# A change to a kernel

A Trainium2 kernel in Tile for eight cores. Each change is traced through the code before it is run; then its result is given, and at the end why.

## The inputs

From the reference program:

~~~python
kernel_name = 'mk_adaln_attn_ffn_d1_seqx_r8_fb44ea'
~~~

The reference program's inputs, by name, type and shape, before any split over the cores:

~~~text
x: bfloat16 [64, 32, 512]
cond_128: bfloat16 [64, 128]
fside_S_0: bfloat16 [32]
L0_cond_W0: bfloat16 [128, 128]
L0_cond_b0: bfloat16 [128]
L0_cond_W1: bfloat16 [128, 128]
L0_cond_b1: bfloat16 [128]
L0_cond_W2: bfloat16 [128, 8]
L0_cond_b2: bfloat16 [8]
L0_cond_weight: bfloat16 [8, 32, 32, 1]
L0_cond_bias_k: bfloat16 [8, 32]
L0_attn_Wq: bfloat16 [512, 512]
L0_attn_Wkv: bfloat16 [512, 32]
L0_attn_Wo: bfloat16 [512, 512]
L0_cond2_weight: bfloat16 [32, 8, 9]
L0_cond2_c_weight: bfloat16 [32, 128]
L0_ffn_W_org: bfloat16 [512, 512]
L0_ffn_lora_down: bfloat16 [8, 512, 64]
L0_ffn_lora_up: bfloat16 [8, 64, 512]
L0_ffn_lora_keys: bfloat16 [8, 128]
L0_ffn_Wq: bfloat16 [128, 512]
~~~

## The kernel

This version passes the check below.

~~~python
import ml_dtypes
import numpy as np
import concourse.bass as bass
from concourse import mybir
from concourse.libnrt import PhysicalAddress, logical_to_physical_core_id
from concourse.replica_groups import get_dma_mask_from_physical
BF = mybir.dt.bfloat16
FP = mybir.dt.float32
HF = mybir.dt.float16
ACTF = mybir.ActivationFunctionType
ALU = mybir.AluOpType
AX = mybir.AxisListType
ET = mybir.EngineType
def input_shard_spec():
    return {
        "x": (("core_a", "core_b", "hbm"), None, None),
        "cond_128": (("core_a", "core_b", "hbm"), None),
    }
def _const_tables():
    p = np.arange(128)
    a = np.zeros((128, 270), np.float32)
    a[:, 0:128] = np.eye(128)
    a[:, 128:132] = (p[:, None] // 32) == np.arange(4)[None, :]
    a[:, 132:136] = 0.25 * (((p[:, None] // 16) % 4) == np.arange(4)[None, :])
    a[:, 136:140] = ((p[:, None] % 32) // 8) == np.arange(4)[None, :]
    a[:, 140:142] = ((p[:, None] // 32) % 2) == np.arange(2)[None, :]
    a[:, 142:270] = (p[:, None] % 32) == (p[None, :] % 32)
    sel = np.zeros((8, 256), np.float32)
    for t in range(2):
        sel[:, 128 * t:128 + 128 * t] = np.arange(8)[:, None] == (4 * t + p[None, :] // 32)
    slopes = np.array([(2.0 ** (-0.25)) ** (i + 1) for i in range(32)], np.float32)
    q = np.arange(32)
    rel = (q[None, :] - q[:, None]).astype(np.float32)
    bias = slopes[None, :, None] * rel[:, None, :]
    bias = np.where((q[None, :] <= q[:, None])[:, None, :], bias, -1e30)
    hi = bias.astype(ml_dtypes.bfloat16)
    lo = np.where(bias > -1e29, bias - hi.astype(np.float32), 0.0)
    b = np.zeros((128, 512), np.float32)
    for j in range(2):
        hs = [8 * n + 4 * j + i for n in (0, 2, 1, 3) for i in range(4)]
        b[64 * j:64 * j + 32] = hi.astype(np.float32)[:, hs].reshape(32, 512)
        b[64 * j + 32:64 * j + 64] = lo[:, hs].reshape(32, 512)
    def split3(z):
        r = []
        for _ in range(3):
            w = z.astype(ml_dtypes.bfloat16).astype(np.float32)
            r.append(w)
            z = z - w
        return np.stack(r)
    c = np.zeros((70, 1152), np.float32)
    for gq in range(8):
        h = 8 * (0, 2, 1, 3)[gq % 4] + 4 * (gq // 4) + p // 32
        k = p % 32
        sl = slice(128 * gq, 128 * gq + 128)
        c[0:16, sl] = np.arange(16)[:, None] == (4 * (gq % 4) + p // 32)[None, :]
        c[32:64, sl] = q[:, None] == k[None, :]
        c[64:67, sl] = split3((slopes[h] * k).astype(np.float32))
        c[67:70, sl] = split3(-slopes[h])
    c[32:64, 1024:] = np.where(q[:, None] > (p % 32)[None, :], -1e30, 0.0)
    c[64:67, 1024:] = 1.0
    c[67:70, 1024:] = (p % 32)[None, :]
    return tuple(z.astype(ml_dtypes.bfloat16) for z in (a, b, sel, c))
def kernel(tc, ins, outs):
    nc = tc.nc
    v, s, g, t_, y_ = nc.vector, nc.scalar, nc.gpsimd, nc.tensor, nc.sync
    out = outs[0]
    ta, tb, ts, tl = _const_tables()
    ca_d = nc.inline_tensor(ta, name="const_a")
    cs_d = nc.inline_tensor(ts, name="const_s")
    cb_d = nc.inline_tensor(tb, name="const_b")
    cl_d = nc.inline_tensor(tl, name="const_l")
    with (
        tc.tile_pool(name="sb", bufs=1) as sb,
        tc.tile_pool(name="psum", bufs=1, space=bass.MemoryType.PSUM) as pp,
    ):
        def sbt(name, shape, dt=BF):
            return sb.tile(shape, dt, name=name, tag=name)
        def ps(t, shape=(128, 512), dt=FP):
            return pp.tile(list(shape), dt, name=f"w{t}", tag=f"w{t}", bufs=2)
        def ps2(t):
            return pp.tile([128, 512], FP, name=f"S{t}", tag=f"S{t}", bufs=2)
        def bc(ap, dim, n):
            a = ap.unsqueeze(dim)
            sh = list(a.shape)
            sh[dim] = n
            return a.broadcast_to(sh)
        recv = [[sbt(f"recv{k}{d}", [128, 4, 256]) for d in range(2)] for k in range(4)]
        osb = [sbt(f"osb{k}", [128, 256]) for k in range(4)]
        condT, cond = sbt("condT", [128, 8]), sbt("cond", [8, 128])
        W0, W1b, W2b = sbt("W0", [128, 128]), sbt("W1b", [128, 128]), sbt("W2b", [128, 8])
        W2, fs = sbt("W2", [128, 8], FP), sbt("fs", [32, 1])
        b0, b1, b2 = sbt("b0", [1, 128]), sbt("b1", [1, 128]), sbt("b2", [1, 8])
        ca, cb, csel = sbt("ca", [128, 270]), sbt("cb", [128, 512]), sbt("csel", [8, 256])
        cl = sbt("cl", [70, 1152])
        p32, p32c = sbt("p32", [32, 8, 33]), sbt("p32c", [32, 200])
        x = [sbt(f"x{t}", [128, 512]) for t in range(2)]
        Wq, Wkv, Wo = sbt("Wq", [128, 4, 512]), sbt("Wkv", [128, 4, 32]), sbt("Wo", [128, 4, 512])
        Worg, down, up = sbt("Worg", [128, 16, 128]), sbt("down", [128, 8, 4, 64]), sbt("up", [128, 4, 512])
        Wqf, keys = sbt("Wqf", [128, 512]), sbt("keys", [8, 128])
        ones = sbt("ones", [128, 128])
        xp = [sbt(f"xp{t}", [128, 520]) for t in range(2)]
        ysr = [sbt(f"ysr{t}", [128, 4, 4, 32]) for t in range(2)]
        xr = ins["x"].rearrange("(t b) s h -> t (b s) h", t=2)
        dum = sbt("dum", [128, 1], FP)
        v.memset(dum[:], 0.0)
        v.memset(ones[:], 1.0)
        s.activation(dum[:], dum[:], ACTF.Gelu)
        y_.dma_start(out=condT[:], in_=ins["cond_128"].rearrange("b d -> d b"))
        y_.dma_start(out=W0[:], in_=ins["L0_cond_W0"][:, :])
        y_.dma_start(out=b0[:], in_=ins["L0_cond_b0"][:].unsqueeze(0))
        y_.dma_start(out=W1b[:], in_=ins["L0_cond_W1"][:, :])
        y_.dma_start(out=b1[:], in_=ins["L0_cond_b1"][:].unsqueeze(0))
        y_.dma_start(out=p32[:, :, 0:32], in_=ins["L0_cond_weight"].rearrange("k o i one -> o k (i one)"))
        y_.dma_start(out=ca[:], in_=ca_d[:, :])
        y_.dma_start(out=x[0][:], in_=xr[0])
        y_.dma_start(out=Wkv[:], in_=ins["L0_attn_Wkv"].rearrange("(c p) n -> p c n", p=128))
        y_.dma_start(out=x[1][:], in_=xr[1])
        y_.dma_start(out=cb[:], in_=cb_d[:, :])
        y_.dma_start(out=Wq[:], in_=ins["L0_attn_Wq"].rearrange("(c p) n -> p c n", p=128))
        y_.dma_start(out=cl[:], in_=cl_d[:, :])
        wor = ins["L0_attn_Wo"].rearrange("(n m e) o -> n e m o", n=2, m=4)
        for n in range(2):
            y_.dma_start(out=Wo[64 * n:64 * n + 64], in_=wor[n])
        y_.dma_start(out=down[:].rearrange("p e c r -> p e (c r)"),
                     in_=ins["L0_ffn_lora_down"].rearrange("e (p c) r -> p e (c r)", c=4))
        y_.dma_start(out=Wqf[:], in_=ins["L0_ffn_Wq"][:, :])
        y_.dma_start(out=up[:], in_=ins["L0_ffn_lora_up"].rearrange("(ch e) r o -> (e r) ch o", e=2))
        wgr = ins["L0_ffn_W_org"].rearrange("(b i) (a j) -> a i b j", i=32, a=4)
        for a in range(4):
            y_.dma_start(out=Worg[32 * a:32 * a + 32], in_=wgr[a])
        g.dma_start(out=W2b[:], in_=ins["L0_cond_W2"][:, :])
        g.dma_start(out=p32[:, :, 32], in_=ins["L0_cond_bias_k"].rearrange("k o -> o k"))
        g.dma_start(out=b2[:], in_=ins["L0_cond_b2"][:].unsqueeze(0))
        g.dma_start(out=csel[:], in_=cs_d[:, :])
        g.dma_start(out=p32c[:, 0:72], in_=ins["L0_cond2_weight"].rearrange("o i t -> o (i t)"))
        g.dma_start(out=p32c[:, 72:200], in_=ins["L0_cond2_c_weight"][:, :])
        g.dma_start(out=fs[:], in_=ins["fside_S_0"][:].unsqueeze(1))
        g.dma_start(out=cond[:], in_=ins["cond_128"][:, :])
        ident = ca[:, 0:128]
        m4, m8, mg, m2 = ca[:, 128:132], ca[:, 132:136], ca[:, 136:140], ca[:, 140:142]
        ind = ca[:, 142:270]
        with (
            tc.collective(replica_groups=[list(range(8))], shared_outs=[r[:] for k in recv for r in k], sems=8) as cc,
            tc.manual_schedule(engines={ET.PE, ET.Activation, ET.DVE, ET.Pool}),
        ):
            S = [[ps2(t), ps2(t)] for t in range(2)]
            warm = S[1][0]
            def spin(n):
                for _ in range(2 * n):
                    t_.matmul(warm[:, 0:64], lhsT=ones[:], rhs=ones[:, 0:64], start=True, stop=True)
            spin(20)
            p1 = ps(0)
            t_.matmul(p1[:, 0:8], lhsT=W0[:], rhs=condT[:], start=True, stop=False)
            t_.matmul(p1[:, 0:8], lhsT=b0[:], rhs=ones[0:1, 0:8], start=False, stop=True)
            h1, h1h, h1l = sbt("h1", [128, 8], FP), sbt("h1h", [128, 8]), sbt("h1l", [128, 8])
            s.activation(h1h[:], p1[:, 0:8], ACTF.Gelu)
            s.activation(h1[:], p1[:, 0:8], ACTF.Gelu)
            v.tensor_tensor(h1l[:], h1[:], h1h[:], ALU.subtract)
            spin(6)
            p2 = ps(1)
            t_.matmul(p2[:, 0:8], lhsT=b1[:], rhs=ones[0:1, 0:8], start=True, stop=False)
            t_.matmul(p2[:, 0:8], lhsT=W1b[:], rhs=h1h[:], start=False, stop=False)
            t_.matmul(p2[:, 0:8], lhsT=W1b[:], rhs=h1l[:], start=False, stop=True)
            h2 = sbt("h2", [128, 8], FP)
            s.activation(h2[:], p2[:, 0:8], ACTF.Gelu)
            s.activation(dum[:], p2[:, 0:1], ACTF.Exp, scale=0.0)
            v.tensor_copy(W2[:], W2b[:])
            spin(4)
            p3 = ps(0)
            t_.matmul(p3[0:8, 0:8], lhsT=h2[:], rhs=W2[:], start=True, stop=False)
            spin(3)
            t_.matmul(p3[0:8, 0:8], lhsT=ones[0:1, 0:8], rhs=b2[:], start=False, stop=True)
            spin(2)
            prep = ps(1)
            t_.matmul(prep[:, 0:264], lhsT=ind[0:32], rhs=p32[:].rearrange("p k i -> p (k i)"), start=True, stop=True)
            lm = sbt("lm", [8, 1], FP)
            v.tensor_reduce(lm[:], p3[0:8, 0:8], AX.X, ALU.max, negate=True)
            spin(5)
            att16, ls, lr16 = sbt("att16", [8, 8], HF), sbt("ls", [8, 1], FP), sbt("lr16", [8, 1], HF)
            s.activation(att16[:], p3[0:8, 0:8], ACTF.Exp, bias=lm[:], accum_out=ls[:])
            prm = sbt("prm", [128, 8, 33])
            v.tensor_copy(prm[:].rearrange("p k i -> p (k i)"), prep[:, 0:264])
            with nc.allow_low_precision("softmax denominators in fp16, like the weights they scale"):
                v.reciprocal(lr16[:], ls[:])
            patt = ps(0)
            for t in range(2):
                t_.matmul(patt[:, 8 * t:8 * t + 8], lhsT=csel[:, 128 * t:128 * t + 128], rhs=att16[:],
                          start=True, stop=True)
            plr = ps(1)
            for t in range(2):
                t_.matmul(plr[:, t:t + 1], lhsT=csel[:, 128 * t:128 * t + 128], rhs=lr16[:],
                          start=True, stop=True)
            spin(6)
            pm = ps(1)
            t_.matmul(pm[:, 0:200], lhsT=ind[0:32], rhs=p32c[:], start=True, stop=True)
            prm2 = sbt("prm2", [128, 200])
            s.copy(prm2[:], pm[:, 0:200])
            for t in range(2):
                for hf in range(2):
                    t_.matmul(S[t][hf][:], lhsT=ind[64 * hf:64 * hf + 64],
                              rhs=cb[64 * hf:64 * hf + 64], start=True, stop=True, skip_group_check=True)
            aggT, dagb = [], []
            attc = sbt("attc", [128, 18], FP)
            lrs = attc[:, 16:18]
            E = sbt("convE", [128, 9, 4, 8])
            wv = prm2[:, 0:72].rearrange("p (i t) -> p t i", i=8)
            m4r = sbt("m4r", [128, 2, 4], FP)
            for t in range(2):
                tmp = sbt(f"aggtmp{t}", [128, 8, 33], FP)
                if t == 0:
                    v.tensor_tensor(tmp[:], prm[:], bc(patt[:, 0:8], 2, 33), ALU.mult)
                    v.tensor_copy(attc[:, 0:16], patt[:, 0:16])
                    v.tensor_copy(lrs, plr[:, 0:2])
                else:
                    g.tensor_tensor(tmp[:], prm[:], bc(attc[:, 8:16], 2, 33), ALU.mult)
                    g.tensor_tensor(E[:], bc(wv, 2, 4), bc(bc(mg, 1, 9), 3, 8), ALU.mult)
                agg = sbt(f"agg{t}", [128, 33], FP)
                v.tensor_reduce(agg[:], tmp[:].rearrange("p k i -> p i k"), AX.X, ALU.add)
                if t == 0:
                    v.tensor_tensor(m4r[:], bc(m4, 1, 2), bc(lrs, 2, 4), ALU.mult)
                agt = sbt(f"agt{t}", [128, 32], FP)
                v.transpose(agt[:], agg[:, 0:32])
                ags = sbt(f"ags{t}", [128, 1], FP)
                v.tensor_tensor(ags[:], agg[:, 32:33], lrs[:, t:t + 1], ALU.mult)
                ab = sbt(f"aggT{t}", [128, 4, 32], HF)
                v.tensor_tensor(ab[:], bc(agt[:], 1, 4), bc(m4r[:, t, :], 2, 32), ALU.mult)
                aggT.append(ab)
                db = sbt(f"dagb{t}", [128, 128], HF)
                s.activation(db[:], ident, ACTF.Copy, scale=ags[:])
                dagb.append(db)
            WkR = sbt("WkR", [128, 4, 128])
            for c in range(4):
                g.tensor_copy(WkR[:, c, :].rearrange("p (h d) -> p h d", h=8), bc(Wkv[:, c, 0:16], 1, 8))
            Rm = [[sbt(f"Rm{t}{j}", [70, 128]) for j in range(2)] for t in range(2)]
            Vb = [sbt(f"Vb{t}", [128, 4, 68]) for t in range(2)]
            ETr, Wc = sbt("convET", [128, 9, 32]), sbt("Wc", [128, 9, 66])
            wsum = sbt("wsum", [128, 9], FP)
            g.dma_start(out=keys[:], in_=ins["L0_ffn_lora_keys"][:, :])
            for t in range(2):
                g.tensor_copy(Vb[t][:, :, 64:68], bc(m4, 1, 4))
                g.memset(xp[t][:, 0:4], 0.0)
                g.memset(xp[t][:, 516:520], 0.0)
            for t in range(2):
                for j in range(2):
                    g.tensor_copy(Rm[t][j][:], cl[:, 1024:1152])
            st = [dict(), dict()]
            def stage_a(t):
                cT = sbt(f"cT{t}", [128, 4, 128], HF)
                for j in range(2):
                    pcT = ps(t)
                    for k in range(2):
                        c = 2 * j + k
                        t_.matmul(pcT[:, 128 * k:128 * k + 128], lhsT=x[t][:, c * 128:(c + 1) * 128],
                                  rhs=aggT[t][:].rearrange("p b o -> p (b o)"),
                                  start=(k == 0), stop=True, skip_group_check=True)
                    t_.matmul(pcT[:, 0:256].rearrange("p (c n) -> p c n", c=2), lhsT=ones[:], rhs=bc(dagb[t][:], 1, 2),
                              start=False, stop=True, skip_group_check=True)
                    (s.copy, v.tensor_copy)[j](cT[:, 2 * j:2 * j + 2].rearrange("p c n -> p (c n)"), pcT[:, 0:256])
                st[t]["cT"] = cT
            def stage_kv(t):
                cT = st[t]["cT"]
                pkv = ps(t)
                for c in range(4):
                    t_.matmul(pkv[:, 0:128], lhsT=WkR[:, c, :], rhs=cT[:, c, :],
                              start=(c == 0), stop=(c == 3))
                for c in range(4):
                    t_.matmul(pkv[:, 128:144], lhsT=cT[:, c, :], rhs=Wkv[:, c, 16:32], start=(c == 0), stop=(c == 3))
                Kb = sbt(f"Kb{t}", [128, 4, 4, 32], HF)
                Vp = sbt(f"Vp{t}", [128, 16], HF)
                Ve = sbt(f"Ve{t}", [128, 4, 16], HF)
                v.tensor_tensor(Kb[:], bc(pkv[:, 0:128].rearrange("p (b k) -> p b k", b=4), 2, 4),
                                bc(bc(m8, 1, 4), 3, 32), ALU.mult)
                v.tensor_copy(Vp[:], pkv[:, 128:144])
                g.tensor_tensor(Ve[:], bc(Vp[:], 1, 4), bc(m4, 2, 16), ALU.mult)
                st[t].update(Ve=Ve, Kb=Kb)
            def stage_q(t, j):
                cT = st[t]["cT"]
                if j == 0:
                    st[t]["qT"] = sbt(f"qT{t}", [128, 4, 128], HF)
                pq, qT = ps(t), st[t]["qT"]
                for i in range(2):
                    n = j + 2 * i
                    for c in range(4):
                        t_.matmul(pq[:, i * 128:(i + 1) * 128], lhsT=Wq[:, c, n * 128:(n + 1) * 128],
                                  rhs=cT[:, c, :], start=(c == 0), stop=(c == 3))
                s.copy(qT[:, 2 * j:2 * j + 2].rearrange("p c n -> p (c n)"), pq[:, 0:256])
            def stage_v(part):
                if part == 0:
                    pv = st[0]["pv"] = ps(1)
                    for t in range(2):
                        t_.matmul(pv[:, 64 * t:64 * t + 64], lhsT=ind,
                                  rhs=st[t]["Ve"][:].rearrange("p b d -> p (b d)"), start=True, stop=True)
                else:
                    Vr = sbt("Vr", [128, 2, 4, 16], HF)
                    s.copy(Vr[:].rearrange("p t b d -> p (t b d)"), st[0]["pv"][:, 0:128])
                    for t in range(2):
                        g.tensor_tensor(Vb[t][:, :, 0:64].rearrange("p b (h d) -> p b h d", h=4), bc(Vr[:, t], 2, 4),
                                        bc(bc(m4, 1, 4), 3, 16), ALU.mult)
            def stage_s(t):
                qT, Kb = st[t]["qT"], st[t]["Kb"]
                for n in range(4):
                    for hf in range(2):
                        for b in range(4):
                            t_.matmul(S[t][hf][32 * b:32 * b + 32, n * 128:n * 128 + 128],
                                      lhsT=qT[64 * hf:64 * hf + 64, n, 32 * b:32 * b + 32],
                                      rhs=Kb[64 * hf:64 * hf + 64, b].rearrange("p h k -> p (h k)"),
                                      start=False, stop=True, skip_group_check=True)
            def stage_stq(t):
                qT, Kb = st[t]["qT"], st[t]["Kb"]
                ST = [ps(t), ps(t)]
                for b in range(4):
                    for j in range(2):
                        t_.matmul(ST[j][:].rearrange("p (n q) -> p n q", n=4)[:, :, 32 * b:32 * b + 32],
                                  lhsT=Kb[64 * j:64 * j + 64, b].rearrange("p h k -> p (h k)"),
                                  rhs=qT[64 * j:64 * j + 64, :, 32 * b:32 * b + 32],
                                  start=(b == 0), stop=True, skip_group_check=True)
                st[t]["ST"] = ST
                st[t]["AT"] = [sbt(f"AT{t}{j}", [128, 4, 128]) for j in range(2)]
            def stage_max(t, j):
                mx = sbt(f"mx{t}{j}", [128, 16])
                s3 = S[t][j][:].rearrange("p (h k) -> p h k", h=16)
                with nc.allow_low_precision("row max rounded to bf16"):
                    v.tensor_reduce(mx[:], s3, AX.X, ALU.max, negate=True)
                st[t][f"mx{j}"] = mx
            def stage_mt(t, j):
                mx = st[t][f"mx{j}"]
                pm = S[t][j][:, 0:64].bitcast(BF)
                t_.transpose(pm[0:16, 0:128], mx[:], ident)
                (v.tensor_copy if (t, j) == (1, 0) else s.copy)(Rm[t][j][0:16, :], pm[0:16, 0:128])
            def stage_ep(t, j):
                ST = st[t]["ST"][j]
                for k in range(4):
                    gq = 4 * j + k
                    t_.matmul(ST[:, 128 * k:128 * k + 128], lhsT=cl[:, 128 * gq:128 * gq + 128], rhs=Rm[t][j][:],
                              start=False, stop=True, skip_group_check=True)
            def stage_ea(t, j):
                s.activation(st[t]["AT"][j][:].rearrange("p g n -> p (g n)"), st[t]["ST"][j][:], ACTF.Exp)
            def stage_av(t, j):
                AT = st[t]["AT"][j]
                if j == 0:
                    st[t]["pO"] = [None, None]
                    st[t]["oT"] = sbt(f"oT{t}", [128, 4, 128])
                pO = st[t]["pO"][j] = ps2(t)
                for k in range(4):
                    for b in range(4):
                        t_.matmul(pO[32 * b:32 * b + 32, 68 * k:68 * k + 68],
                                  lhsT=AT[:, k, 32 * b:32 * b + 32], rhs=Vb[t][:, b, :],
                                  start=True, stop=True, skip_group_check=True)
            def stage_n(t, j):
                po = st[t]["pO"][j][:, 0:272].rearrange("p (g n) -> p g n", g=4)
                rD = sbt(f"rD{t}{j}", [128, 4, 4], FP)
                v.reciprocal(rD[:], po[:, :, 64:68])
                on = sbt(f"on{t}{j}", [128, 256])
                v.tensor_tensor(on[:].rearrange("p (g h d) -> p g h d", g=4, h=4),
                                po[:, :, 0:64].rearrange("p g (h d) -> p g h d", h=4), bc(rD[:], 3, 16), ALU.mult)
                st[t][f"on{j}"] = on
            def stage_ot(t, j):
                on, oT = st[t][f"on{j}"], st[t]["oT"]
                pt = ps(0, (128, 1024), BF)
                for k in range(2):
                    t_.transpose(pt[:, 128 * k:128 * k + 128], on[:, 128 * k:128 * k + 128], ident)
                s.copy(oT[:, j::2], pt[:, 0:256].rearrange("p (c n) -> p c n", c=2))
            def stage_o(t, j):
                oT = st[t]["oT"]
                if j == 0:
                    st[t]["px"] = ps2(t)
                px = st[t]["px"]
                for c in (j, j + 2):
                    t_.matmul(px[:], lhsT=oT[:, c, :], rhs=Wo[:, c, :], start=(c == 0), stop=(c == 3))
                if j == 1:
                    v.tensor_tensor(xp[t][:, 4:516], px[:], x[t][:], ALU.add)
            def stage_conv(t, cs_):
                if cs_[0] == 0:
                    st[t].update(yT=sbt(f"yT{t}", [128, 4, 128]), py=[ps2(t), ps2(t)])
                yT, py = st[t]["yT"], st[t]["py"]
                for c in cs_:
                    for tt in range(-1, 9):
                        for r in range(2):
                            rs = slice(64 * r, 64 * r + 64)
                            o = py[r][:, 66 * c:66 * c + 66]
                            if tt < 0:
                                t_.matmul(o, lhsT=ones[rs, :], rhs=dctx[t][rs, :], start=True, stop=False)
                            else:
                                t_.matmul(o, lhsT=xp[t][rs, c + tt:c + tt + 509:4], rhs=Wc[rs, tt, :],
                                          start=False, stop=(tt == 8))
                for r in range(2 if cs_[-1] == 3 else 0):
                    pv = py[r][:, 0:264].rearrange("p (c n) -> p c n", c=4)
                    s.copy(ysr[t][:, :, 2 * r:2 * r + 2, 0], pv[:, :, 64:66])
                    s.copy(yT[:, :, 64 * r:64 * r + 64], pv[:, :, 0:64])
            def stage_pc(t):
                co = st[t]["co"]
                pC = ps(1 - t)
                for c in range(4):
                    t_.matmul(pC[:, 4 * c:4 * c + 4], lhsT=co[:, 2 * c:2 * c + 2, :].rearrange("p e r -> p (e r)"),
                              rhs=ident[:, 0:128:32], start=True, stop=True)
                Cc = sbt(f"Cc{t}", [128, 16], FP)
                v.tensor_copy(Cc[:], pC[:, 0:16])
                st[t]["Cc"] = Cc
            def stage_router(t):
                pl = ps(1)
                for c in range(4):
                    t_.matmul(pl[:, 0:8], lhsT=ysr[t][:, c].rearrange("p b o -> p (b o)"), rhs=G[:, c, :],
                              start=(c == 0), stop=(c == 3))
                st[t]["pl"] = pl
            def stage_rs(t):
                pl = st[t]["pl"]
                rm = sbt(f"rm{t}", [128, 1], FP)
                v.tensor_reduce(rm[:], pl[:, 0:8], AX.X, ALU.max, negate=True)
                re = sbt(f"re{t}", [128, 8], FP)
                rsum = sbt(f"rsum{t}", [128, 1], FP)
                s.activation(re[:], pl[:, 0:8], ACTF.Exp, bias=rm[:], accum_out=rsum[:])
                rr = sbt(f"rr{t}", [128, 1], FP)
                v.reciprocal(rr[:], rsum[:])
                st[t].update(re=re, rr=rr)
            def stage_co(t):
                re, rr = st[t]["re"], st[t]["rr"]
                co = sbt(f"co{t}", [128, 8, 64])
                v.tensor_scalar(co[:], bc(re[:], 2, 64), rr[:], None, ALU.mult)
                st[t]["co"] = co
            def stage_h(t):
                yT = st[t]["yT"]
                ph = st[t]["ph"] = [ps(t), ps(t)]
                for n in range(4):
                    for c in range(4):
                        t_.matmul(ph[n // 2][:, (n % 2) * 128:(n % 2 + 1) * 128],
                                  lhsT=downc[:, c, n * 128:(n + 1) * 128], rhs=yT[:, c, :],
                                  start=(c == 0), stop=(c == 3))
            def stage_hs(t):
                ph, Cc = st[t]["ph"], st[t]["Cc"]
                hs = st[t]["hs"] = [sbt(f"hs{t}{i}", [128, 2, 128]) for i in range(2)]
                for i in range(2):
                    v.tensor_tensor(hs[i][:].rearrange("p c (b n) -> p (c b) n", b=4),
                                    ph[i][:, 0:256].rearrange("p (cb n) -> p cb n", n=32),
                                    bc(Cc[:, 8 * i:8 * i + 8], 2, 32), ALU.mult)
            def stage_base(t, ks):
                yT, w = st[t]["yT"], 256 >> t
                for k in ks:
                    po = st[t].setdefault("po", {})[k] = ps2((t + k // 2) % 2)
                    for c in range(4):
                        t_.matmul(po[:, 0:w], lhsT=yT[:, c, :], rhs=WoT[:, c, w * k:w * k + w],
                                  start=(c == 0), stop=(c == 3))
            def stage_out(t, ks):
                hs, w = st[t]["hs"], 256 >> t
                for k in ks:
                    po = st[t]["po"][k]
                    for c in range(4):
                        t_.matmul(po[:, 0:w], lhsT=hs[c // 2][:, c % 2, :], rhs=up[:, c, w * k:w * k + w],
                                  start=False, stop=True, skip_group_check=True)
                    o, h = (k, 0) if t == 0 else (2 + k // 2, 128 * (k % 2))
                    v.tensor_tensor(osb[o][:, h:h + w], po[:, 0:w], xp[t][:, 4 + w * k:4 + w * k + w], ALU.add)
            def send(pieces, first):
                for arm in tc.SwitchCoreId([ET.Pool], n=128):
                    r = arm.logical % 8
                    root = logical_to_physical_core_id(arm.logical - r, arm.pa.node_id)
                    rpa = PhysicalAddress.from_phys(root)
                    for k, cols in pieces:
                        if r != 0:
                            cc.remote_dma(recv[k][r // 4][:, r % 4, cols], osb[k][:, cols], pid=rpa.pnc,
                                          routing_id=rpa.rid,
                                          dma_engine_mask=get_dma_mask_from_physical(arm.pa.phys, root),
                                          remote_sem=cc.sems[2 * k + r // 4])
                    if r == 0:
                        if first:
                            cc.wait_entry_barrier(synchronizes=[])
                        for k in sorted({k for k, _ in pieces}):
                            n = sum(kk == k for kk, _ in pieces)
                            for d in range(2):
                                tot = sum(
                                    bin(get_dma_mask_from_physical(
                                        logical_to_physical_core_id(arm.logical + q, arm.pa.node_id),
                                        arm.pa.phys)).count("1")
                                    for q in range(4 * d + (d == 0), 4 * d + 4))
                                cc.wait_inc(cc.sems[2 * k + d], n * tot, acquire=[recv[k][d][:]])
            cj = [sbt(f"cj{t}", [128, 128], FP) for t in range(2)]
            dctx = [sbt(f"dctx{t}", [128, 66]) for t in range(2)]
            cs = [sbt(f"cs{t}", [128, 1], FP) for t in range(2)]
            def prep_conv_b():
                v.transpose(ETr[:].rearrange("p t o -> p (t o)"), E[:].rearrange("p t a b -> p (t a b)"))
            def prep_conv_c():
                v.tensor_reduce(wsum[:], ETr[:], AX.X, ALU.add)
            def prep_conv_d():
                g.tensor_tensor(Wc[:, :, 0:64].rearrange("p t (b o) -> p t b o", b=2), bc(ETr[:], 2, 2),
                                bc(bc(m2, 1, 9), 3, 32), ALU.mult)
                g.tensor_tensor(Wc[:, :, 64:66], bc(wsum[:], 2, 2), bc(m2, 1, 9), ALU.mult)
            def prep_ctx_a():
                pr = ps(0)
                crep = sbt("crep", [128, 257])
                t_.matmul(pr[:, 256:257], lhsT=ind[0:32], rhs=fs[:], start=True, stop=True)
                for t in range(2):
                    t_.matmul(pr[:, 128 * t:128 * t + 128], lhsT=csel[:, 128 * t:128 * t + 128], rhs=cond[:],
                              start=True, stop=True)
                s.copy(crep[:], pr[:, 0:257])
                st[0]["fb"] = crep[:, 256:257]
                for t in range(2):
                    g.tensor_tensor(cj[t][:], crep[:, 128 * t:128 * t + 128], prm2[:, 72:200], ALU.mult)
            def prep_ctx(t):
                v.tensor_reduce(cs[t][:], cj[t][:], AX.X, ALU.add)
            def prep_dctx(t):
                g.tensor_tensor(cs[t][:], cs[t][:], st[0]["fb"], ALU.add)
                for r in range(2):
                    rs = slice(64 * r, 64 * r + 64)
                    g.tensor_scalar(dctx[t][rs, 0:64], ident[rs, rs], cs[t][rs], None, ALU.mult)
                g.tensor_scalar(dctx[t][:, 64:66], m2, cs[t][:], None, ALU.mult)
            G = sbt("G", [128, 4, 8])
            kT = sbt("kT", [128, 8])
            def prep_router_a():
                pk = ps(1)
                t_.matmul(pk[:, 0:8], lhsT=keys[:], rhs=ident[0:8, 0:8], start=True, stop=True)
                s.copy(kT[:], pk[:, 0:8])
            def prep_router_b():
                pk = ps(1)
                for c in range(4):
                    t_.matmul(pk[:, 8 * c:8 * c + 8], lhsT=Wqf[:, c::4], rhs=kT[:], start=True, stop=True)
                s.activation(G[:].rearrange("p c e -> p (c e)"), pk[:, 0:32], ACTF.Copy,
                             scale=float(1.0 / (32.0 * np.sqrt(128.0))))
            WoT = sbt("WoT", [128, 4, 512])
            downc = sbt("downc", [128, 4, 512])
            def prep_downc(c):
                g.tensor_copy(downc[:, c, :].rearrange("p (e r) -> p e r", e=8), down[:, :, c, :])
            def prep_wot(c):
                v.transpose(WoT[:, c, :], Worg[:].rearrange("p b j -> p (b j)")[:, c::4])
            stage_a(0)
            prep_conv_b()
            stage_a(1)
            stage_kv(0)
            stage_q(0, 0)
            stage_q(1, 0)
            stage_q(0, 1)
            stage_kv(1)
            stage_q(1, 1)
            prep_ctx_a()
            prep_conv_c()
            stage_s(0)
            stage_stq(0)
            stage_max(0, 0)
            stage_max(0, 1)
            stage_s(1)
            stage_v(0)
            prep_downc(0)
            stage_v(1)
            prep_conv_d()
            stage_mt(0, 0)
            stage_stq(1)
            stage_mt(0, 1)
            stage_max(1, 0)
            stage_max(1, 1)
            stage_ep(0, 0)
            stage_ea(0, 0)
            stage_ep(0, 1)
            stage_ea(0, 1)
            stage_mt(1, 0)
            stage_av(0, 0)
            stage_mt(1, 1)
            for t in range(2):
                prep_ctx(t)
            stage_n(0, 0)
            stage_ep(1, 0)
            stage_ea(1, 0)
            stage_av(0, 1)
            stage_ep(1, 1)
            stage_ea(1, 1)
            stage_n(0, 1)
            prep_dctx(0)
            prep_dctx(1)
            for c in range(1, 4):
                prep_downc(c)
            for t in range(2):
                g.memset(ysr[t][:], 0.0)
            stage_ot(0, 0)
            stage_av(1, 0)
            stage_n(1, 0)
            stage_ot(0, 1)
            stage_av(1, 1)
            stage_n(1, 1)
            stage_o(0, 0)
            stage_o(0, 1)
            stage_ot(1, 0)
            stage_ot(1, 1)
            prep_wot(0)
            prep_router_a()
            stage_o(1, 0)
            stage_o(1, 1)
            prep_wot(1)
            prep_router_b()
            stage_conv(0, (0, 1, 2, 3))
            prep_wot(2)
            stage_conv(1, (0, 1))
            stage_router(0)
            stage_rs(0)
            stage_co(0)
            prep_wot(3)
            stage_h(0)
            stage_pc(0)
            stage_hs(0)
            stage_conv(1, (2, 3))
            stage_base(0, (0, 1))
            stage_router(1)
            stage_rs(1)
            stage_co(1)
            stage_out(0, (0, 1))
            send([(0, slice(0, 256)), (1, slice(0, 256))], True)
            stage_h(1)
            stage_pc(1)
            stage_hs(1)
            stage_base(1, (0, 1, 2))
            stage_out(1, (0, 1))
            stage_base(1, (3,))
            stage_out(1, (2, 3))
            send([(2 + q // 2, slice(128 * (q % 2), 128 * (q % 2) + 128)) for q in range(4)], False)
        o4 = out.rearrange("(r t b) s h -> t (b s) r h", r=8, t=2)
        for arm in tc.SwitchCoreId([ET.SP], n=128):
            if arm.logical % 8 == 0:
                for t in range(2):
                    for src in range(3):
                        for k in range(2):
                            cols = slice(256 * k, 256 * k + 256)
                            rows, buf = ((0, osb[2 * t + k][:]), (slice(1, 4), recv[2 * t + k][0][:, 1:4]),
                                         (slice(4, 8), recv[2 * t + k][1][:]))[src]
                            y_.dma_start(out=o4[t][:, rows, cols], in_=buf)
~~~

## The check

Each version is built for the chip and then run in the instruction-level simulator with its race detector on. The run must end, and the outputs must be finite and agree with the reference within bounds. A version can fail by a data race, a semaphore race, a deadlock, NaN or inf, wrong values, a read of memory that it has not written, or a refusal by the build. The simulator fills memory that was never written with NaN and refuses most reads of bytes that still belong to an earlier tile. Tile gives a tile its slot at its first write; tiles of one tag take their slots in the order in which the code first writes them, while other ready work may be reordered; a deadlock over slots is found when the kernel is built.

## Change 1, to the kernel above

~~~diff
--- before.py
+++ after.py
@@ -76,7 +76,7 @@
         def sbt(name, shape, dt=BF):
             return sb.tile(shape, dt, name=name, tag=name)
         def ps(t, shape=(128, 512), dt=FP):
-            return pp.tile(list(shape), dt, name=f"w{t}", tag=f"w{t}", bufs=2)
+            return pp.tile(list(shape), dt, name=f"w{t}", tag="w", bufs=4)
         def ps2(t):
             return pp.tile([128, 512], FP, name=f"S{t}", tag=f"S{t}", bufs=2)
         def bc(ap, dim, n):
@@ -84,7 +84,8 @@
             sh = list(a.shape)
             sh[dim] = n
             return a.broadcast_to(sh)
-        recv = [[sbt(f"recv{k}{d}", [128, 4, 256]) for d in range(2)] for k in range(4)]
+        recv = [[sbt(f"recv{k}{d}", [128, 1 << d, 256]) for d in range(3)] for k in range(4)]
+        routes = ((1,), (4, 5), (2, 3, 6, 7))
         osb = [sbt(f"osb{k}", [128, 256]) for k in range(4)]
         condT, cond = sbt("condT", [128, 8]), sbt("cond", [8, 128])
         W0, W1b, W2b = sbt("W0", [128, 128]), sbt("W1b", [128, 128]), sbt("W2b", [128, 8])
@@ -140,7 +141,7 @@
         m4, m8, mg, m2 = ca[:, 128:132], ca[:, 132:136], ca[:, 136:140], ca[:, 140:142]
         ind = ca[:, 142:270]
         with (
-            tc.collective(replica_groups=[list(range(8))], shared_outs=[r[:] for k in recv for r in k], sems=8) as cc,
+            tc.collective(replica_groups=[list(range(8))], shared_outs=[r[:] for k in recv for r in k], sems=12) as cc,
             tc.manual_schedule(engines={ET.PE, ET.Activation, ET.DVE, ET.Pool}),
         ):
             S = [[ps2(t), ps2(t)] for t in range(2)]
@@ -232,6 +233,8 @@
             for c in range(4):
                 g.tensor_copy(WkR[:, c, :].rearrange("p (h d) -> p h d", h=8), bc(Wkv[:, c, 0:16], 1, 8))
             Rm = [[sbt(f"Rm{t}{j}", [70, 128]) for j in range(2)] for t in range(2)]
+            m8f = sbt("m8f", [128, 4], FP)
+            g.tensor_copy(m8f[:], m8)
             Vb = [sbt(f"Vb{t}", [128, 4, 68]) for t in range(2)]
             ETr, Wc = sbt("convET", [128, 9, 32]), sbt("Wc", [128, 9, 66])
             wsum = sbt("wsum", [128, 9], FP)
@@ -259,7 +262,7 @@
                 st[t]["cT"] = cT
             def stage_kv(t):
                 cT = st[t]["cT"]
-                pkv = ps(t)
+                pkv = ps(0)
                 for c in range(4):
                     t_.matmul(pkv[:, 0:128], lhsT=WkR[:, c, :], rhs=cT[:, c, :],
                               start=(c == 0), stop=(c == 3))
@@ -268,16 +271,21 @@
                 Kb = sbt(f"Kb{t}", [128, 4, 4, 32], HF)
                 Vp = sbt(f"Vp{t}", [128, 16], HF)
                 Ve = sbt(f"Ve{t}", [128, 4, 16], HF)
-                v.tensor_tensor(Kb[:], bc(pkv[:, 0:128].rearrange("p (b k) -> p b k", b=4), 2, 4),
-                                bc(bc(m8, 1, 4), 3, 32), ALU.mult)
-                v.tensor_copy(Vp[:], pkv[:, 128:144])
+                pk = pkv[:, 0:128].rearrange("p (b k) -> p b k", b=4)
+                if t == 0:
+                    v.tensor_tensor(Kb[:], bc(pk, 2, 4), bc(bc(m8, 1, 4), 3, 32), ALU.mult)
+                    v.tensor_copy(Vp[:], pkv[:, 128:144])
+                else:
+                    for i in range(4):
+                        s.activation(Kb[:, :, i, :], pk, ACTF.Copy, scale=m8f[:, i:i + 1])
+                    s.copy(Vp[:], pkv[:, 128:144])
                 g.tensor_tensor(Ve[:], bc(Vp[:], 1, 4), bc(m4, 2, 16), ALU.mult)
                 st[t].update(Ve=Ve, Kb=Kb)
-            def stage_q(t, j):
+            def stage_q(t, j, w):
                 cT = st[t]["cT"]
                 if j == 0:
                     st[t]["qT"] = sbt(f"qT{t}", [128, 4, 128], HF)
-                pq, qT = ps(t), st[t]["qT"]
+                pq, qT = ps(w), st[t]["qT"]
                 for i in range(2):
                     n = j + 2 * i
                     for c in range(4):
@@ -307,7 +315,7 @@
                                       start=False, stop=True, skip_group_check=True)
             def stage_stq(t):
                 qT, Kb = st[t]["qT"], st[t]["Kb"]
-                ST = [ps(t), ps(t)]
+                ST = [ps(1 - t), ps(1 - t)]
                 for b in range(4):
                     for j in range(2):
                         t_.matmul(ST[j][:].rearrange("p (n q) -> p n q", n=4)[:, :, 32 * b:32 * b + 32],
@@ -356,7 +364,7 @@
                 st[t][f"on{j}"] = on
             def stage_ot(t, j):
                 on, oT = st[t][f"on{j}"], st[t]["oT"]
-                pt = ps(0, (128, 1024), BF)
+                pt = ps(1, (128, 1024), BF)
                 for k in range(2):
                     t_.transpose(pt[:, 128 * k:128 * k + 128], on[:, 128 * k:128 * k + 128], ident)
                 s.copy(oT[:, j::2], pt[:, 0:256].rearrange("p (c n) -> p c n", c=2))
@@ -415,7 +423,7 @@
             def stage_co(t):
                 re, rr = st[t]["re"], st[t]["rr"]
                 co = sbt(f"co{t}", [128, 8, 64])
-                v.tensor_scalar(co[:], bc(re[:], 2, 64), rr[:], None, ALU.mult)
+                (v, g)[t].tensor_scalar(co[:], bc(re[:], 2, 64), rr[:], None, ALU.mult)
                 st[t]["co"] = co
             def stage_h(t):
                 yT = st[t]["yT"]
@@ -455,22 +463,23 @@
                     rpa = PhysicalAddress.from_phys(root)
                     for k, cols in pieces:
                         if r != 0:
-                            cc.remote_dma(recv[k][r // 4][:, r % 4, cols], osb[k][:, cols], pid=rpa.pnc,
+                            d = next(i for i, m in enumerate(routes) if r in m)
+                            cc.remote_dma(recv[k][d][:, routes[d].index(r), cols], osb[k][:, cols], pid=rpa.pnc,
                                           routing_id=rpa.rid,
                                           dma_engine_mask=get_dma_mask_from_physical(arm.pa.phys, root),
-                                          remote_sem=cc.sems[2 * k + r // 4])
+                                          remote_sem=cc.sems[3 * k + d])
                     if r == 0:
                         if first:
                             cc.wait_entry_barrier(synchronizes=[])
                         for k in sorted({k for k, _ in pieces}):
                             n = sum(kk == k for kk, _ in pieces)
-                            for d in range(2):
+                            for d in range(3):
                                 tot = sum(
                                     bin(get_dma_mask_from_physical(
                                         logical_to_physical_core_id(arm.logical + q, arm.pa.node_id),
                                         arm.pa.phys)).count("1")
-                                    for q in range(4 * d + (d == 0), 4 * d + 4))
-                                cc.wait_inc(cc.sems[2 * k + d], n * tot, acquire=[recv[k][d][:]])
+                                    for q in routes[d])
+                                cc.wait_inc(cc.sems[3 * k + d], n * tot, acquire=[recv[k][d][:]])
             cj = [sbt(f"cj{t}", [128, 128], FP) for t in range(2)]
             dctx = [sbt(f"dctx{t}", [128, 66]) for t in range(2)]
             cs = [sbt(f"cs{t}", [128, 1], FP) for t in range(2)]
@@ -523,23 +532,30 @@
             prep_conv_b()
             stage_a(1)
             stage_kv(0)
-            stage_q(0, 0)
-            stage_q(1, 0)
-            stage_q(0, 1)
+            stage_q(0, 0, 0)
+            stage_q(0, 1, 1)
+            stage_q(1, 0, 1)
             stage_kv(1)
-            stage_q(1, 1)
-            prep_ctx_a()
-            prep_conv_c()
             stage_s(0)
-            stage_stq(0)
             stage_max(0, 0)
             stage_max(0, 1)
+            stage_q(1, 1, 0)
+            stage_stq(0)
+            stage_mt(0, 0)
             stage_s(1)
             stage_v(0)
             prep_downc(0)
             stage_v(1)
+            prep_ctx_a()
             prep_conv_d()
-            stage_mt(0, 0)
+            stage_mt(0, 1)
+            stage_max(1, 0)
+            stage_max(1, 1)
+            prep_conv_c()
+            stage_ep(0, 0)
+            stage_ea(0, 0)
+            stage_ep(0, 1)
+            stage_ea(0, 1)
             stage_stq(1)
             stage_mt(0, 1)
             stage_max(1, 0)
@@ -589,14 +605,14 @@
             stage_rs(0)
             stage_co(0)
             prep_wot(3)
+            stage_conv(1, (2, 3))
             stage_h(0)
             stage_pc(0)
             stage_hs(0)
-            stage_conv(1, (2, 3))
-            stage_base(0, (0, 1))
             stage_router(1)
             stage_rs(1)
             stage_co(1)
+            stage_base(0, (0, 1))
             stage_out(0, (0, 1))
             send([(0, slice(0, 256)), (1, slice(0, 256))], True)
             stage_h(1)
@@ -607,13 +623,20 @@
             stage_base(1, (3,))
             stage_out(1, (2, 3))
             send([(2 + q // 2, slice(128 * (q % 2), 128 * (q % 2) + 128)) for q in range(4)], False)
-        o4 = out.rearrange("(r t b) s h -> t (b s) r h", r=8, t=2)
-        for arm in tc.SwitchCoreId([ET.SP], n=128):
+        o5 = out.rearrange("(a c d t b) s h -> t c (b s) a d h", a=2, c=2, d=2, t=2)
+        def store(eng, k, src, a):
+            t, cols = k // 2, slice(256 * (k % 2), 256 * (k % 2) + 256)
+            if src < 2:
+                dst, buf = o5[t][0][:, 0, src, cols], (osb[k][:], recv[k][0][:, 0])[src]
+            elif src == 2:
+                dst, buf = o5[t][0][:, 1, :, cols], recv[k][1][:]
+            else:
+                dst, buf = o5[t][1][:, a, :, cols], recv[k][2][:, 2 * a:2 * a + 2]
+            eng.dma_start(out=dst, in_=buf)
+        for arm in tc.SwitchCoreId([ET.SP, ET.Activation], n=128):
             if arm.logical % 8 == 0:
-                for t in range(2):
-                    for src in range(3):
-                        for k in range(2):
-                            cols = slice(256 * k, 256 * k + 256)
-                            rows, buf = ((0, osb[2 * t + k][:]), (slice(1, 4), recv[2 * t + k][0][:, 1:4]),
-                                         (slice(4, 8), recv[2 * t + k][1][:]))[src]
-                            y_.dma_start(out=o4[t][:, rows, cols], in_=buf)
+                for eng, k, src, a in ((y_, 0, 0, 0), (y_, 1, 0, 0), (s, 0, 1, 0), (s, 1, 1, 0), (y_, 0, 2, 0), (y_, 1, 2, 0),
+                                       (s, 0, 3, 0), (s, 0, 3, 1), (s, 1, 3, 0), (s, 1, 3, 1),
+                                       (y_, 2, 0, 0), (y_, 3, 0, 0), (s, 2, 1, 0), (s, 3, 1, 0), (y_, 2, 2, 0),
+                                       (y_, 3, 2, 0), (s, 2, 3, 0), (s, 2, 3, 1), (s, 3, 3, 0), (y_, 3, 3, 1)):
+                    store(eng, k, src, a)
~~~

### Trace

1. The diff, hunk by hunk.
   - `ps`: tags `w0` and `w1` (2 banks each) become one tag `w` with 4.
   - `recv`: three blocks per k, of 1, 2 and 4 rows; `routes` added; `sems` 8 to 12.
   - `m8f`: a new FP32 SBUF tile, written on Pool.
   - `stage_kv`: `ps(0)`; for t=1, ACT writes `Kb` and `Vp`.
   - `stage_q`, `stage_stq`, `stage_ot`: other `ps` arguments.
   - `stage_co`: Pool for t=1.
   - `send`: indices and waits follow `routes`.
   - Call list: q, s, max, mt, `prep_ctx_a`, `prep_conv_c`, ep, ea and stq are reordered.
   - Tail: `stage_conv(1, (2, 3))` earlier, `stage_base(0, …)` later.
   - Stores: `o5` view, and the SP and ACT queues.

2. PSUM space. Four `w` banks plus `S0` and `S1` with two each make 8 banks of 2 KiB, as before. The `pt` tile of [128, 1024] BF is 2 KiB, one bank. Space closes. Since every `ps` tile now has tag `w`, the argument of `ps` only changes a name.

3. `recv` and semaphores. Is any row sent to the wrong place? r=1 gives d=0, index 0, sem 3k. r=5 gives d=1, index 1, sem 3k+1. r=7 gives d=2, index 3, sem 3k+2. The highest is 3·3+2 = 11, inside 12. The wait sums masks over `routes[d]`, exactly the senders of that semaphore: 1, 2 and 4 cores. For k=2, n=2, since two pieces carry k=2, and each sender issues both. The counts match.

4. Stores. In `o5` the row is r = 4a+2c+d. src 0 and 1 take a=0, c=0, d=0 and 1: rows 0 and 1. src 2 takes a=1, c=0: rows 4 and 5 from `recv[k][1]`. src 3 takes c=1: rows 2, 3 for a=0 from slots 0:2, and rows 6, 7 for a=1 from slots 2:4, as `routes[2]` orders them. Each of the four k values is listed with all five pieces, 20 in total. No row is missing.

5. New operands. `g.tensor_copy(m8f[:], m8)` is SBUF to SBUF and stands before `stage_kv(1)`, its reader. `s.activation(Kb[:, :, i, :], pk, ACTF.Copy, scale=m8f[:, i:i + 1])` reads PSUM on ACT; i from 0 to 3 covers all of `Kb`, with the product that `m8` gave before. The Pool `tensor_scalar` in `stage_co` reads `re` and `rr`, both SBUF. The Trainium skill's PSUM page forbids Pool any PSUM operand, and none is used here.

6. The call list is written out from `stage_kv(1)`: s(0), max(0,0), max(0,1), q(1,1), stq(0), mt(0,0), s(1), v(0), downc(0), v(1), `prep_ctx_a`, `prep_conv_d`, mt(0,1), max(1,0), max(1,1), `prep_conv_c`, ep(0,0), ea(0,0), ep(0,1), ea(0,1), stq(1). Then the unchanged lines follow: mt(0,1), max(1,0), max(1,1), ep(0,0), ea(0,0), ep(0,1), ea(0,1), mt(1,0). Two matters need tests: `prep_conv_d` precedes `prep_conv_c`, and a block is called twice.

7. Who writes `wsum` before `prep_conv_d`? The reader is `g.tensor_tensor(Wc[:, :, 64:66], bc(wsum[:], 2, 2), bc(m2, 1, 9), ALU.mult)`. The tile is `wsum = sbt("wsum", [128, 9], FP)`, which only declares it. Its only writer is `v.tensor_reduce(wsum[:], ETr[:], AX.X, ALU.add)` in `prep_conv_c`. In the old list `prep_conv_c()` stood before `stage_s(0)`, well ahead of `prep_conv_d()`. In the new one it comes after. Dependencies follow the order in which code is traced, so the Pool read is ordered before the DVE write (a write after a read), not behind it. No memset covers `wsum`. The read therefore takes 128 × 9 FP32 values that nothing has written, on every schedule. `ETr`, the other input there, is written by `prep_conv_b`, called after `stage_a(0)`, so that half of `Wc` is sound.

8. Does the duplicated block change values? First pass: ep(0,0) adds the mask, slopes and negated max into `ST` with `start=False`, and ea writes `AT`. Second pass: the same `st[0]["ST"]` banks receive the same matmuls again, then ea overwrites `AT`. The position bias, with its slopes and k, is added twice. The attention weights of t=0 would be wrong. The second mt(0,1) and the second max(1, j) only repeat the same numbers; the repeated `mx1j` tile has one slot, whose first owner has no reader and can be released.

9. Does the duplicate also jam the `w` slots? `ST` of t=0 holds two slots until the second ea(0,1). Between stq(0) and stq(1), `pv` and `pr` take the other two and give them back after `s.copy` in v(1) and `prep_ctx_a`. stq(1) then needs two slots while the PE's second ep(0, j) is queued behind it. With slots taken from whatever is free, the slots of `pv` and `pr` serve, and nothing waits in a circle. Only a strict rotation would give stq(1) the slots of `ST` of t=0, whose last accessors are behind stq(1), and that would lock. Allocation is from a free pool, so this remains a lesser possibility.

10. Tail order. conv(1, (2,3)) before h(0) uses `py` of t=1, in the two `S1` banks or `S0` banks as allocated by `ps2(1)`, and is evacuated by ACT before `stage_base(0, …)` needs banks. In the `w` tag, `ph` takes two, `pC` one and `pl` one: four in all, each with a reader already ahead of the next request. This closes.

11. Weighing. The communication, stores and operands hold. The read of `wsum` before its only write is certain and does not depend on timing; it sits early in the kernel. The doubled bias is certain too, but shows only after that read. A lock over `w` slots at build is possible only under rotation. The expected first failure is the read of unwritten `wsum`.

Verdict before the run: it reads memory that it has not written, or goes out of bounds (chance of passing: 2 in 100).

### Result

The version read memory that it had not written, or went out of bounds.

~~~text
concourse.bass_interp.WorkerFailure: Worker process crashed during simulation: 1 (exit code 1), 2 (exit code 1), 3 (exit code 1), 4 (exit code 1), 5 (exit code 1), 6 (exit code 1), 7 (exit code 1), 8 (exit code 1)
Worker 1 raised RuntimeError: Attempt to read data for sbuf tensor wsum_373 (id: 89) accessed memory that's uninitialized
(The other workers' errors are in this exception's `raised`, and on stderr.)
~~~

## Trying a fix

Step 7 found it: `wsum_373` is the `wsum` tile, read in `prep_conv_d` before `prep_conv_c` writes it; all eight workers fail. The repair calls the writer first. Step 8's doubled block is the same merge slip, so its second copy, after `stage_stq(1)`, goes too.

~~~diff
--- before.py
+++ after.py
@@ -548,14 +548,6 @@
             stage_v(1)
             prep_ctx_a()
+            prep_conv_c()
             prep_conv_d()
-            stage_mt(0, 1)
-            stage_max(1, 0)
-            stage_max(1, 1)
-            prep_conv_c()
-            stage_ep(0, 0)
-            stage_ea(0, 0)
-            stage_ep(0, 1)
-            stage_ea(0, 1)
-            stage_stq(1)
             stage_mt(0, 1)
             stage_max(1, 0)
@@ -565,4 +557,5 @@
             stage_ep(0, 1)
             stage_ea(0, 1)
+            stage_stq(1)
             stage_mt(1, 0)
             stage_av(0, 0)
~~~

`wsum` is now written from `ETr` before Pool reads it, and the position bias enters `ST` of t=0 once. With the first copy kept, both `ea(0, j)` precede `stage_stq(1)`, so its two `w` slots are free even under rotation. No tile is added. What remains is a fault that the early stop hid, perhaps in the two-queue stores or the twelve semaphores; both were traced and hold. Chance of passing: 87 in 100.

The patched version passed the check.

The pass confirms that the patched version runs clean (it was not run on a chip); no run tested either half alone, so the need to delete the doubled block rests on step 8's argument and not on a run. The patch cures the read and keeps the rest of the change. The DVE reduce now stands ahead of `stage_max(1, 0)`, and `prep_conv_d` waits for it, as its read of `wsum` requires. The call could also stand before `stage_s(0)`, as in the kernel above.

## Why change 1 failed

The rule comes from the code order and the message: in straight-line code a read gets no dependency on a write traced after it, and `sbt(...)` writes nothing. What protected these lines was call order alone.

A chip would be harmed (not run): whatever those SBUF bytes held, times `m2`, would become columns 64:66 of `Wc`, which `stage_conv` multiplies and copies to `ysr` for the router.

The trace in hindsight. The forecast was right; step 7 decided it. In step 10 one statement is false: it places `py` of t=1 in "the two `S1` banks or `S0` banks". `ps2(1)` carries only tag `S1`, and `stage_base(0, …)` takes `S0` for both k, because `(t + k // 2) % 2` is 0. Its conclusion survives.

Step 9 left a slot lock open on a guess about rotation; the failing version reached simulation, so its build found none. Step 8's doubled bias was a second fault that no run showed by itself. The patched version lacks it: each `stage_ep(0, j)` is called once.

To carry over. When a change reorders calls to helper stages that share tiles declared outside them, list each tile's writer call and check that it stands before the first reader call in the new list; also look for calls that now appear twice on an accumulating bank.
